# A change to a kernel

A Trainium2 kernel in raw Bass. Each change is traced through the code before it is run; then its result is given, and at the end why.

## The inputs

From the reference program:

~~~python
kernel_name = 'mk_macaron_d2_jaxref_r8_605f00'
~~~

The reference program's inputs, by name, type and shape:

~~~text
L0_attn_X: float32 [16, 512, 128]
L0_attn_W_Q: float32 [8, 128, 16]
L0_attn_W_K: float32 [8, 128, 16]
L0_attn_W_V: float32 [8, 128, 16]
L0_attn_W_G: float32 [128, 128]
L0_attn_W_O: float32 [128, 128]
L0_attn_gn_weight: float32 [128]
L0_attn_gn_bias: float32 [128]
L0_ffn_kernel: float32 [128, 128]
L0_ffn_bias: float32 [128]
L0_ffn_a: float32 [128, 16]
L0_ffn_b: float32 [16, 128]
L1_attn_Wq: float32 [128, 128]
L1_attn_Wk: float32 [128, 128]
L1_attn_Wv: float32 [256, 128]
L1_attn_Wg: float32 [256, 128]
L1_attn_Wo: float32 [128, 256]
L1_attn_gnorm_w: float32 [64]
L1_ffn_w_router: float32 [128]
L1_ffn_W1: float32 [128, 512]
L1_ffn_b1: float32 [512]
L1_ffn_W2: float32 [512, 128]
L1_ffn_b2: float32 [128]
~~~

## The kernel

This version passes the check below. Parts that the changes do not touch are left out, as marked.

~~~python
from contextlib import ExitStack
import numpy as np
import concourse.bass as bass
from concourse import mybir
ALU = mybir.AluOpType
ACT = mybir.ActivationFunctionType
AX = mybir.AxisListType
F32 = mybir.dt.float32
BF16 = mybir.dt.bfloat16
I32 = mybir.dt.int32
P = 128
NB, NT = 16, 4
S = NT * P
G = 2
EPS = 1e-5
H0, E0 = 8, 16
H1, K1, V1 = 4, 32, 64
VF = H1 * V1
FH = 512
NF = FH // P
TOPK = S // 2
REP, ROUNDS = 8, 8
BANK = 512
BK = 96
LN_STEPS = ("stats", "mv", "sq", "ve", "rstd", "xn", "t", "xt")
X0, X1, X2 = 5, 6, 7
class Slot:
    def __init__(self, k, counts, parity, loads=None):
        self.k, self.counts, self.parity = k, counts, parity
        self.loads = loads
    def count(self, d):
        return self.counts[d + 2]
    def batch(self, d):
        return self.k + d
    def buf(self, d):
        return (self.parity + d) % 2
def run_slots(eng, slot, start, loads=False):
    def peeled(k):
        slot(Slot(k, [start + k + d + 1 for d in range(-2, 3)], k % 2, 16 * ((k + 2) // 2 + 1)),
             prepare=k + 1 < NB, score=0 <= k < NB, complete=k >= 1)
# ... lines 41 to 50 left out
def program(nc, x, wq0, wk0, wv0, wg0, wo0, gnw, gnb, kern, bias, fa, fb,
            wq1, wk1, wv1, wg1, wo1, gcol, wr, w1, b1, w2, b2,
            ident_d, tri_d, bd0_d, bd1_d, hm_d, rot0_d, rot1_d, blk_d, rs_d, out):
    with ExitStack() as ctx:
        def sb(name, shape, dt=F32):
            return ctx.enter_context(nc.sbuf_tensor(name, shape, dt))
        def sem(name):
            return ctx.enter_context(nc.semaphore(name))
# ... lines 59 to 90 left out
        x1 = [sb(f"x1_{p}", [P, NT, P]) for p in range(2)]
        gate = [sb(f"gate{p}", [P, NT * VF]) for p in range(2)]
        x2 = sb("x2", [P, NT, P])
        xn = {n: sb(f"xn_{n}", [P, NT, P]) for n in "pc"}
        st6 = {n: sb(f"st6_{n}", [P, NT, 6]) for n in "pc"}
        mv = {n: sb(f"mv_{n}", [P, 5, NT]) for n in "pc"}
        ve = {n: sb(f"ve_{n}", [P, NT]) for n in "pc"}
        rstd = {n: sb(f"rstd_{n}", [P, NT]) for n in "pc"}
        xt = {n: sb(f"xt_{n}", [P, NT, P]) for n in ("p", "c", "r")}
        qkr = sb("qkr", [P, 2, NT, P])
        ra = sb("ra", [P, 2 * S])
# ... lines 102 to 117 left out
        PS = ctx.enter_context(nc.psum_tensor("ps", [P, 8 * BANK], F32))
        def bank(k, a=0, n=BANK):
            return PS[:, k * BANK + a:k * BANK + a + n]
# ... lines 121 to 126 left out
        srep = srep_f.rearrange("p (j b r) -> p j b r", j=NT, b=NB)
        names = [f"{st}_{k}" for st in ("ln_f1", "ln_ret", "ln_f2", "ln_mod") for k in LN_STEPS]
        names += [f"{k}{c}" for k in ("sc", "msk", "h", "act") for c in range(4)]
        names += ["ffn1", "x1", "qk", "v_mm", "vv", "g_mm", "prod", "qkr", "v", "tanh", "gate", "tqk", "qm", "state",
                  "um", "um1", "state_sum", "av0", "av1", "av2", "y", "sq", "var", "gve", "grstd", "yn", "ynw", "ynb",
                  "gy", "tg", "gt", "wo", "x2", "ffn2", "x3", "rprod", "score", "mod", "ystore", "base"]
# ... lines 133 to 135 left out
        def wait(eng, name, count):
            if not isinstance(count, int) or count > 0:
                eng.wait_ge(s[name], count)
        block = ctx.enter_context(nc.Block())
        @block.sync
        def _(sp):
            def load_x(b, p):
                sp.dma_start(xin[p][:], x[bass.ds(b, 1)].rearrange("a (j p) n -> (a p) j n", p=P)) \
                    .then_inc(s[f"x_in{p}"], 16)
            def load(dst, src):
                sp.dma_start(dst, src).then_inc(s["w_load"], 16)
            load_x(0, 0)
            load_x(1, 1)
            with nc.allow_non_contiguous_dma("weights, once"):
# ... lines 150 to 154 left out
                load(brow[0:1, 1, :], b2.rearrange("(a n) -> a n", a=1))
                for n, w in enumerate((wq0, wk0, wv0)):
                    load(w_qkvg[:, n, :].rearrange("p (h e) -> p h e", h=H0), w.rearrange("h p e -> p h e"))
                load(w_qkvg[:, 3, :], wg0)
                load(w_o0[:], wo0)
                load(gnw_b[:], gnw.rearrange("(a n) -> a n", a=1).to_broadcast((P, P)))
                load(gnb_b[:], gnb.rearrange("(a n) -> a n", a=1).to_broadcast((P, P)))
                load(w_qkv1[:, 0:P], wq1)
                load(w_qkv1[:, P:2 * P], wk1)
# ... lines 164 to 178 left out
            def store_x(b):
                sp.dma_start(out[bass.ds(b, 1)].rearrange("a (j p) n -> (a p) j n", p=P),
                             base[:, bass.ds(b * S, S)].rearrange("p (j n) -> p j n", j=NT)).then_inc(s["store"], 16)
# ... lines 182 to 188 left out
        N_LOADS = 30
        @block.tensor
        def _(pe):
            def transpose4(st, src, k, count):
                wait(pe, f"{st}_xn", count)
                for j in range(NT):
                    mm = nc.tensor.transpose(bank(k, j * P, P), src[:, j, :], ident[:])
                mm.then_inc(s[f"{st}_t"], 1)
            def tilewise(out_at, xt_src, w, n, signal=None):
                for j in range(NT):
                    mm = nc.tensor.matmul(out_at(j), xt_src[:, j, :], w, start=True, stop=True,
                                          skip_group_check=True)
                if signal:
                    mm.then_inc(s[signal], 1)
            def ffn(st, src, k, count, signal):
                wait(pe, f"{st}_xt", count)
                nc.tensor.matmul(bank(k), ones_b[:], bias_f[:].rearrange("p j n -> p (j n)"),
                                 start=True, stop=False, skip_group_check=True)
                for j in range(NT):
                    mm = nc.tensor.matmul(bank(k, j * P, P), src[:, j, :], w_ffn[:],
                                          start=False, stop=(j == NT - 1), skip_group_check=True)
                mm.then_inc(s[signal], 1)
            def project_qk(w, signal):
                for q in range(2):
                    for j in range(NT):
                        mm = nc.tensor.matmul(bank(X1 + q, j * P, P), xt["p"][:, j, :], w[q], start=True, stop=True,
                                              skip_group_check=True)
                mm.then_inc(s[signal], 1)
            def transpose_qk(k, count):
                wait(pe, "qkr", count)
                for q in range(2):
                    for j in range(NT):
                        mm = nc.tensor.transpose(bank(k + q, j * P, P), qkr[:, q, j, :], ident[:])
                mm.then_inc(s["tqk"], 1)
            def states(k, width):
                for c in range(NT - 1):
                    mm = nc.tensor.matmul(bank(k, c * width, width), qkr[:, 1, c, :], vv[:, c, 0:width],
                                          start=True, stop=True, skip_group_check=True)
                mm.then_inc(s["state"], 1)
            def scores(c, k, heads):
                for g in range(heads // 4):
                    mm = nc.tensor.matmul(bank(k + g), kt[:, c * P:(c + 1) * P],
                                          qm[:, (c * heads + 4 * g) * P:(c * heads + 4 * g + 4) * P],
                                          start=True, stop=True)
                mm.then_inc(s[f"sc{c}"], 1)
            def attend(a, c, sl, heads):
# ... lines 235 to 242 left out
                for h in range(heads):
                    off = at + (h // 2 * P if a == "b" else 0)
                    mm = nc.tensor.matmul(PS[:, off:off + P], sc[c % 2][:, h * P:(h + 1) * P],
                                          vm[:, (c * heads + h) * P:(c * heads + h + 1) * P],
                                          start=(c == 0 and h == 0), stop=(h == heads - 1),
                                          skip_group_check=True)
                mm.then_inc(s["y"] if c == NT - 1 else s[f"av{c}"], 1)
            def routed_up(f, k):
                nc.tensor.matmul(bank(k), w1_s[:, f, :], xt["r"][:].rearrange("p j n -> p (j n)"),
                                 start=True, stop=True).then_inc(s[f"h{f}"], 1)
            def routed_down(f, count):
                wait(pe, f"act{f}", count)
                if f == 0:
                    nc.tensor.matmul(bank(X0), ones_b[:], bias_2[:].rearrange("p j n -> p (j n)"),
                                     start=True, stop=False, skip_group_check=True)
                for j in range(NT):
                    mm = nc.tensor.matmul(bank(X0, j * P, P), hid[:, f, j * P:(j + 1) * P],
                                          w2_s[:, f, :], start=False, stop=(f == NF - 1 and j == NT - 1),
                                          skip_group_check=True)
                if f == NF - 1:
                    mm.then_inc(s["mod"], 1)
            pe.wait_ge(s["w_load"], 16 * N_LOADS)
            nc.tensor.transpose(PS[0:16, 0:P], fa_s, ident[:]).then_inc(s["w_pe"], 1)
            pe.wait_ge(s["w_act"], 1)
            nc.tensor.matmul(bank(1, 0, P), faT, fb_s, start=True, stop=True).then_inc(s["w_pe"], 1)
            pe.wait_ge(s["w_step"], W_STEPS)
            pe.wait_ge(s["w_pool"], W_POOL)
            def slot_a(sl, prepare, score, complete):
                now, new, old = sl.count(0), sl.count(1), sl.count(-1)
                if score:
                    wait(pe, "qm", now)
                    scores(0, 0, H0)
                if prepare:
                    wait(pe, "ystore", sl.count(-2))
                    transpose4("ln_f1", xn["p"], X0, new)
                if score:
                    wait(pe, "um", now)
                    scores(1, 2, H0)
                if complete:
                    wait(pe, "gy", old)
                    for j in range(NT):
                        mm = nc.tensor.transpose(bank(X1, j * P, P), t2[:, j * P:(j + 1) * P], ident[:])
                    mm.then_inc(s["tg"], 1)
                if prepare:
                    ffn("ln_f1", xt["p"], X2, new, "ffn1")
                if complete:
                    wait(pe, "gt", old)
                    tilewise(lambda j: bank(X0, j * P, P), gt[:, 0, :].rearrange("p (j n) -> p j n", j=NT), w_o0[:],
                             P, "wo")
                if score:
                    attend("a", 0, sl, H0)
                    scores(2, 0, H0)
                    attend("a", 1, sl, H0)
                if prepare:
                    transpose4("ln_ret", xn["p"], X1, new)
                if score:
                    scores(3, 2, H0)
                if complete:
                    transpose4("ln_f2", xn["c"], X2, old)
                if prepare:
                    wait(pe, "ln_ret_xt", new)
                    if complete:
                        wait(pe, "ln_f2_xt", old)
                    project_qk([w_qkvg[:, 0, :], w_qkvg[:, 1, :]], "qk")
                if complete:
                    ffn("ln_f2", xt["c"], X0, old, "ffn2")
                if score:
                    wait(pe, "msk2", now)
                if prepare:
                    for n in range(2):
                        tilewise(lambda j: bank(n, j * P, P), xt["p"], w_qkvg[:, 2 + n, :], P,
                                 "g_mm" if n else "v_mm")
                if score:
                    attend("a", 2, sl, H0)
                    attend("a", 3, sl, H0)
                if prepare:
                    transpose_qk(X1, new)
                    wait(pe, "vv", new)
                    states(2, P)
                if complete:
                    transpose4("ln_mod", xn["c"], X0, old)
                if prepare:
                    wait(pe, "gate", new)
                if complete:
                    wait(pe, "ln_mod_xt", old)
                    for f, k in enumerate((1, 3, 0, 1)):
                        if f == 2 and prepare:
                            wait(pe, "v", new)
                        if f == 3:
                            wait(pe, "act0", old)
                        routed_up(f, k)
                    for f in range(NF):
                        routed_down(f, old)
            def slot_b(sl, prepare, score, complete):
                now, new, old = sl.count(0), sl.count(1), sl.count(-1)
                if score:
                    wait(pe, "qm", now)
                    scores(0, 0, H1)
                    scores(1, 1, H1)
                if prepare:
                    wait(pe, "ystore", sl.count(-2))
                    transpose4("ln_ret", xn["p"], X0, new)
                if complete:
                    wait(pe, "gy", old)
                    if score:
                        wait(pe, "um", now)
                    for k in range(2):
                        for j in range(NT):
                            mm = nc.tensor.transpose(bank(X1 + k, j * P, P),
                                                     t2[:, j * VF + k * P:j * VF + (k + 1) * P], ident[:])
                    mm.then_inc(s["tg"], 1)
                if score:
                    attend("b", 0, sl, H1)
                    scores(2, 2, H1)
                    attend("b", 1, sl, H1)
                if complete:
                    if prepare:
                        wait(pe, "ln_ret_xt", new)
                    else:
                        wait(pe, "ystore", sl.count(-2))
                    wait(pe, "gt", old)
                    for j in range(NT):
                        for k in range(2):
                            mm = nc.tensor.matmul(bank(X0, j * P, P), gt[:, k, j * P:(j + 1) * P], w_o1[:, k, :],
                                                  start=(k == 0), stop=(k == 1), skip_group_check=True)
                    mm.then_inc(s["wo"], 1)
                if prepare:
                    wait(pe, "ln_ret_xt", new)
                    if score and not complete:
                        wait(pe, "um", now)
                    project_qk([w_qkv1[:, 0:P], w_qkv1[:, P:2 * P]], "qk")
                if score:
                    wait(pe, "msk2", now)
                    scores(3, 2, H1)
                if prepare:
                    tilewise(lambda j: bank(j // 2, (j % 2) * VF, VF), xt["p"], w_qkv1[:, 2 * P:], VF, "v_mm")
                if score:
                    attend("b", 2, sl, H1)
                    attend("b", 3, sl, H1)
                if prepare:
                    wait(pe, "prod", new)
                    tilewise(lambda j: bank(X1 + j // 2, (j % 2) * VF, VF), xt["p"], w_g1[:], VF, "g_mm")
                if complete:
                    transpose4("ln_mod", xn["c"], X0, old)
                if prepare:
                    wait(pe, "v", new)
# ... lines 389 to 392 left out
                if prepare:
                    wait(pe, "gate", new)
                if complete:
                    routed_up(1, X1)
                    routed_up(2, X2)
                    wait(pe, "act0", old)
                    routed_up(3, 0)
# ... lines 400 to 411 left out
                    pe.wait_ge(s["k_dve"], n0 + K_HEAD + K_ROUND * r + K_ROUND - 1)
                    nc.tensor.matmul(bank(1, 0, 1), blkb[:], rankb.bitcast(BF16)[:, 0:1],
                                     start=True, stop=True).then_inc(s["k_pe"], 1)
                pe.wait_ge(s["k_dve"], n0 + K_STEPS - 1)
                for j in range(NT):
                    mm = nc.tensor.transpose(bank(0, j * P, P), msk_a[:, j * P:(j + 1) * P], ident[:])
                mm.then_inc(s["k_pe"], 1)
            run_slots(pe, slot_a, 0)
            pe.wait_ge(s["ystore"], NB)
            topk(0)
            pe.wait_ge(s["k_dve"], K_STEPS)
            run_slots(pe, slot_b, NB)
            pe.wait_ge(s["ystore"], 2 * NB)
            topk(K_STEPS)
        @block.scalar
        def _(act):
            def copy_xt(st, dst, k, count):
                wait(act, f"{st}_t", count)
                nc.scalar.copy(dst[:].rearrange("p j n -> p (j n)"), bank(k)).then_inc(s[f"{st}_xt"], 1)
            def hidden(f, k, count):
                wait(act, f"h{f}", count)
                nc.scalar.activation(hid[:, f, :], bank(k), ACT.Gelu_apprx_tanh,
                                     bias=b1_s[:, f:f + 1]).then_inc(s[f"act{f}"], 1)
            def store_y(sl):
                wait(act, "mod", sl.count(-1))
                nc.scalar.copy(yall[:, bass.ds(sl.batch(-1) * S, S)], bank(X0)).then_inc(s["ystore"], 1)
            def masked_q(a, k, h, heads):
                dst = qm[:, 0:NT * heads * P].rearrange("p (j h n) -> p j h n", j=NT, h=heads)[:, :, h, :]
                col = h if a == "a" else H0 + h
                return nc.scalar.activation(dst, bank(k).rearrange("p (j n) -> p j n", j=NT), ACT.Copy,
                                            scale=hm[:, col:col + 1])
            def load(dst, src):
                act.dma_start(dst, src).then_inc(s["w_load"], 16)
            with nc.allow_non_contiguous_dma("weights, once"):
                load(w_o1[:], wo1.rearrange("(k p) n -> p k n", p=P))
                load(gcol_s[:], gcol)
                load(wr_b[:], wr.rearrange("(a n) -> a n", a=1).to_broadcast((P, P)))
                load(w1_s[:].rearrange("p f n -> p (f n)"), w1)
                load(b1_s[:], b1.rearrange("(f p) -> p f", p=P))
                load(w2_s[:], w2.rearrange("(f p) n -> p f n", p=P))
            act.wait_ge(s["w_pool"], 1)
            nc.scalar.activation(gve[:, 0:1], mhalf[:, 0:1], ACT.Gelu_apprx_tanh)
            act.wait_ge(s["w_pe"], 1)
            nc.scalar.copy(faT, PS[0:16, 0:P]).then_inc(s["w_act"], 1)
            act.wait_ge(s["w_load"], 16 * N_LOADS)
            act.wait_ge(s["vm_zero"], 1)
            def slot_a(sl, prepare, score, complete):
                now, new, old = sl.count(0), sl.count(1), sl.count(-1)
                if prepare:
                    copy_xt("ln_f1", xt["p"], X0, new)
                if complete:
                    wait(act, "tg", old)
                    nc.scalar.copy(gt[:, 0, :], bank(X1)).then_inc(s["gt"], 1)
                if prepare:
                    copy_xt("ln_ret", xt["p"], X1, new)
                if complete:
                    copy_xt("ln_f2", xt["c"], X2, old)
                if prepare:
                    wait(act, "v_mm", new)
                    nc.scalar.copy(vv[:, :, 0:P], bank(0).rearrange("p (j n) -> p j n", j=NT)).then_inc(s["vv"], 1)
                    wait(act, "g_mm", new)
                    wait(act, "gate", now)
                    nc.scalar.activation(th[:, 0:S], bank(1), ACT.Tanh, scale=0.5).then_inc(s["tanh"], 1)
                if score:
                    wait(act, "y", now)
                    nc.scalar.activation(sq[:, 0:S], bank(4), ACT.Square).then_inc(s["sq"], 1)
                if prepare:
                    for j in range(NT):
                        blocks = vm[:, j * H0 * P:(j + 1) * H0 * P]
                        dst = bass.AP(blocks.tensor, blocks.offset, [blocks.ap[0], [P + E0, H0], [1, E0]])
                        last = nc.scalar.copy(dst, bank(0, j * P, P).rearrange("p (h e) -> p h e", h=H0))
                    last.then_inc(s["v"], 1)
                if complete:
                    copy_xt("ln_mod", xt["r"], X0, old)
                if prepare:
                    wait(act, "tqk", new)
                    nc.scalar.copy(kt[:], bank(X2))
                    nc.scalar.copy(qt[:], bank(X1))
                    for h in range(2):
                        masked_q("a", X1, h, H0)
                for g in range(4):
                    if complete:
                        hidden(g, (1, 3, 0, 1)[g], old)
                    if prepare:
                        for h in range(2 + g + g // 2, 3 + g + (g + 1) // 2):
                            last = masked_q("a", X1, h, H0)
                        if g == 3:
                            last.then_inc(s["qm"], 1)
                if complete:
                    store_y(sl)
            def slot_b(sl, prepare, score, complete):
                now, new, old = sl.count(0), sl.count(1), sl.count(-1)
                if prepare:
                    copy_xt("ln_ret", xt["p"], X0, new)
                if complete:
                    wait(act, "tg", old)
                    nc.scalar.copy(gt[:].rearrange("p k n -> p (k n)"), PS[:, X1 * BANK:(X2 + 1) * BANK]) \
                        .then_inc(s["gt"], 1)
                if prepare:
                    wait(act, "v_mm", new)
                    nc.scalar.copy(vv[:].rearrange("p j n -> p (j n)"), PS[:, 0:2 * BANK]).then_inc(s["vv"], 1)
                if score:
                    wait(act, "y", now)
                    nc.scalar.activation(sq[:], PS[:, 3 * BANK:5 * BANK], ACT.Square).then_inc(s["sq"], 1)
                if prepare:
                    for j in range(NT):
                        blocks = vm[:, j * H1 * P:(j + 1) * H1 * P]
                        dst = bass.AP(blocks.tensor, blocks.offset, [blocks.ap[0], [2 * P, 2], [P + V1, 2], [1, V1]])
                        last = nc.scalar.copy(dst, bank(j // 2, (j % 2) * VF, VF)
                                              .rearrange("p (a b e) -> p a b e", a=2, b=2))
                    last.then_inc(s["v"], 1)
                if prepare:
                    wait(act, "g_mm", new)
                    wait(act, "gate", now)
                    nc.scalar.activation(th, PS[:, X1 * BANK:(X2 + 1) * BANK], ACT.Tanh, scale=0.5) \
                        .then_inc(s["tanh"], 1)
                if complete:
                    copy_xt("ln_mod", xt["r"], X0, old)
                if prepare:
                    wait(act, "tqk", new)
                    nc.scalar.copy(kt[:], bank(2))
                    nc.scalar.copy(qt[:], bank(1))
                for g in range(4):
                    if prepare:
                        last = masked_q("b", 1, g, H1)
                        if g == 3:
                            last.then_inc(s["qm"], 1)
                    if complete:
                        hidden(g, (0, X1, X2, 0)[g], old)
                if complete:
                    store_y(sl)
            def sigmoid(total):
                act.wait_ge(s["score"], total)
                nc.scalar.activation(wcol[:], scol[:], ACT.Tanh, scale=0.5).then_inc(s["k_act"], 1)
            run_slots(act, slot_a, 0)
            sigmoid(NB)
            act.wait_ge(s["vm_zero"], 2)
            act.wait_ge(s["k_dve"], K_STEPS)
            run_slots(act, slot_b, NB)
# ... lines 551 to 558 left out
        def _(pool):
            def root(st, n, count):
                wait(pool, f"{st}_ve", count)
                nc.gpsimd.tensor_tensor(rstd[n][:], ve[n][:], mhalf[:, 0:NT], ALU.pow).then_inc(s[f"{st}_rstd"], 1)
            def group_root(n, count):
                wait(pool, "gve", count)
                nc.gpsimd.tensor_tensor(grstd[:, 0:n], gve[:, 0:n], mhalf[:, 0:n], ALU.pow) \
                    .then_inc(s["grstd"], 1)
            def sum_states(n, count):
                wait(pool, "um", count)
                nc.gpsimd.tensor_tensor(um[:, 1, 0:n], um[:, 1, 0:n], um[:, 0, 0:n], ALU.add).then_inc(s["um1"], 1)
                wait(pool, "um1", count)
                nc.gpsimd.tensor_tensor(um[:, 2, 0:n], um[:, 2, 0:n], um[:, 1, 0:n], ALU.add) \
                    .then_inc(s["state_sum"], 1)
            def tiles_of(w):
                return w[:].rearrange("p (a n) -> p a n", a=1).to_broadcast((P, NT, P))
            def router_product(st, count):
                wait(pool, f"{st}_xn", count)
                nc.gpsimd.tensor_tensor(rp[:], xn["c"][:], tiles_of(wr_b), ALU.mult).then_inc(s["rprod"], 1)
            nc.gpsimd.memset(mhalf[:], -0.5).then_inc(s["w_pool"], 1)
            nc.gpsimd.memset(ones_b[:], 1.0).then_inc(s["w_pool"], 1)
# ... lines 580 to 585 left out
            def slot_a(sl, prepare, score, complete):
# ... lines 587 to 599 left out
                if complete:
                    root("ln_f2", "c", old)
                    root("ln_mod", "c", old)
                    router_product("ln_mod", old)
                if score:
                    group_root(4 * H0, now)
            def slot_b(sl, prepare, score, complete):
                now, new, old = sl.count(0), sl.count(1), sl.count(-1)
                if prepare:
                    root("ln_ret", "p", new)
                if score:
                    sum_states(VF, now)
                if complete:
                    root("ln_mod", "c", old)
                    router_product("ln_mod", old)
                if score:
                    group_root(4 * H1, now)
# ... lines 617 to 626 left out
        def _(dve):
# ... lines 628 to 644 left out
            def normalise(st, n, src, count):
                wait(dve, f"{st}_rstd", count)
                for j in range(NT):
                    last = nc.vector.tensor_scalar(xn[n][:, j, :], src[:, j, :], mv[n][:, 0, j:j + 1],
                                                   rstd[n][:, j:j + 1], ALU.subtract, ALU.mult)
                last.then_inc(s[f"{st}_xn"], 1)
            def flat(ap):
                return ap.rearrange("p j n -> p (j n)")
            def residual(k, src, dst, done, signal, count):
                wait(dve, done, count)
                nc.vector.tensor_tensor(flat(dst[:]), bank(k), flat(src[:]), ALU.add).then_inc(s[signal], 1)
                wait(dve, signal, count)
            def rotate(count):
                wait(dve, "qk", count)
                qk = PS[:, X1 * BANK:(X2 + 1) * BANK]
                swapped = qk.rearrange("p (m e) -> p m e", e=2)[:, :, ::-1]
                nc.vector.tensor_tensor(ra[:], qk, rot[:, 0], ALU.mult)
                nc.vector.tensor_tensor(rb[:].rearrange("p (m e) -> p m e", e=2), swapped,
                                        rot[:, 1].rearrange("p (m e) -> p m e", e=2), ALU.mult) \
                    .then_inc(s["prod"], 1)
                wait(dve, "prod", count)
                nc.vector.tensor_tensor(qkr[:].rearrange("p q j n -> p (q j n)"), ra[:], rb[:], ALU.add) \
                    .then_inc(s["qkr"], 1)
            def causal(c, k, heads, sl):
                wait(dve, f"sc{c}", sl.count(0))
                if c < 2:
                    wait(dve, "y", sl.count(-1))
                else:
                    wait(dve, f"av{c - 2}", sl.count(0))
                m = tri[:].rearrange("p (a n) -> p a n", a=1).to_broadcast((P, heads, P))
                nc.vector.tensor_tensor(sc[c % 2][:, 0:heads * P].rearrange("p (h n) -> p h n", h=heads),
                                        PS[:, k * BANK:k * BANK + heads * P].rearrange("p (h n) -> p h n", h=heads),
                                        m, ALU.mult).then_inc(s[f"msk{c}"], 1)
            def mask_states(k, width, bd, count):
                wait(dve, "state", count)
                nc.vector.tensor_tensor(um[:, :, 0:width],
                                        PS[:, k * BANK:k * BANK + 3 * width].rearrange("p (c n) -> p c n", c=3),
                                        bd[:].rearrange("p (a n) -> p a n", a=1).to_broadcast((P, 3, width)),
                                        ALU.mult).then_inc(s["um"], 1)
            def keep_base(sl):
                nc.vector.scalar_tensor_tensor(base[:, bass.ds(sl.batch(-1) * S, S)], flat(xn["c"][:]), 0.5,
                                               flat(x2[:]), ALU.mult, ALU.add).then_inc(s["base"], 1)
            def router_sum(sl):
                wait(dve, "rprod", sl.count(-1))
                nc.vector.tensor_reduce(scol[:, bass.ds(sl.batch(-1) * NT, NT)], rp[:], AX.X, ALU.add) \
                    .then_inc(s["score"], 1)
            def head_sums(heads, width, count):
                n = NT * heads
                wait(dve, "sq", count)
                nc.vector.tensor_reduce(gve[:, 0:n], sq[:, 0:n * width].rearrange("p (h e) -> p h e", e=width),
                                        AX.X, ALU.add).then_inc(s["var"], 1)
                wait(dve, "var", count)
                nc.vector.tensor_scalar(gve[:, 0:n], gve[:, 0:n], 1.0 / width, EPS, ALU.mult, ALU.add) \
                    .then_inc(s["gve"], 1)
            def head_norm(k, heads, width, count):
                n = NT * heads
                wait(dve, "grstd", count)
                nc.vector.tensor_tensor(t2[:, 0:n * width].rearrange("p (h e) -> p h e", e=width),
                                        PS[:, k * BANK:k * BANK + n * width].rearrange("p (h e) -> p h e", e=width),
                                        grstd[:, 0:n].rearrange("p (h a) -> p h a", a=1).to_broadcast((P, n, width)),
                                        ALU.mult).then_inc(s["yn"], 1)
            def kept_tiles(sl, d):
                return base[:, bass.ds(sl.batch(d) * S, S)].rearrange("p (j n) -> p j n", j=NT)
            def combine(sl, d, dst, signal):
                for j in range(NT):
                    at = sl.batch(d) * S + j * P
                    last = nc.vector.scalar_tensor_tensor(
                        dst[:, j, :], yall[:, bass.ds(at, P)], wcol[:, bass.ds(sl.batch(d) * NT + j, 1)],
                        base[:, bass.ds(at, P)], ALU.mult, ALU.add)
                last.then_inc(s[signal], 1)
            def ahead(sl):
                return not isinstance(sl.k, int) or sl.k + 2 < NB
            def input_statistics(p, landed, count):
                wait(dve, f"x_in{p}", landed)
                statistics("ln_f1", "p", xin[p], count)
            input_statistics(0, 16, 1)
            steps = [0]
            def step(ins):
                steps[0] += 1
                ins.then_inc(s["w_step"], 1)
                dve.wait_ge(s["w_step"], steps[0])
            dve.wait_ge(s["w_load"], 16 * N_LOADS)
            step(nc.vector.tensor_reduce(amax[:, 0:1], kern_s, AX.X, ALU.max, apply_absolute_value=True))
            dve.wait_ge(s["w_pool"], 4)
            step(nc.vector.tensor_scalar(brow[0:1, 0, :], brow[0:1, 0, :], 0.5, None, ALU.mult))
            for n, dst in enumerate((bias_f, bias_2)):
                src = brow[0:1, n, :]
                for part in range(3):
                    row = dst[32 * part:32 * part + 1, 0, :]
                    step(nc.vector.tensor_copy(row, src))
                    if part < 2:
                        step(nc.vector.tensor_tensor(bres[0:1, n, part, :], src, row, ALU.subtract))
                        src = bres[0:1, n, part, :]
                    for j in range(1, NT):
                        step(nc.vector.tensor_copy(dst[32 * part:32 * part + 1, j, :], row))
            wv = w_qkvg[:, 2, :].rearrange("p (h e) -> p h e", h=H0)
            step(nc.vector.tensor_reduce(vmean[:], wv, AX.X, ALU.add))
            step(nc.vector.tensor_scalar(vmean[:], vmean[:], -1.0 / E0, None, ALU.mult))
            step(nc.vector.tensor_tensor(wv, wv, vmean[:].rearrange("p (h a) -> p h a", a=1)
                                         .to_broadcast((P, H0, E0)), ALU.add))
            step(nc.vector.tensor_scalar(w_o0[:], w_o0[:], 0.5, None, ALU.mult))
            step(nc.vector.tensor_scalar(w_o1[:], w_o1[:], gcol_s[:, 0:1], 0.5, ALU.mult, ALU.mult))
            step(nc.vector.tensor_copy(blkb[:], blk))
            dve.wait_ge(s["w_pool"], 5)
            step(nc.vector.tensor_scalar(amax[:, 2:3], amax[:, 1:2], 1.0 / 7.0, None, ALU.mult))
            step(nc.vector.reciprocal(amax[:, 3:4], amax[:, 2:3]))
            big_round = 1.5 * 2.0 ** 23
            step(nc.vector.tensor_scalar(w_ffn[:], kern_s, amax[:, 3:4], big_round, ALU.mult, ALU.add))
            step(nc.vector.tensor_scalar(w_ffn[:], w_ffn[:], -big_round, 7.0, ALU.add, ALU.min))
            step(nc.vector.tensor_scalar(w_ffn[:], w_ffn[:], -8.0, amax[:, 2:3], ALU.max, ALU.mult))
            dve.wait_ge(s["w_pe"], 2)
            step(nc.vector.tensor_tensor(w_ffn[:], w_ffn[:], bank(1, 0, P), ALU.add))
            step(nc.vector.tensor_scalar(w_ffn[:], w_ffn[:], 0.5, None, ALU.mult))
            assert steps[0] == W_STEPS, steps[0]
            def slot_a(sl, prepare, score, complete):
                now, new, old = sl.count(0), sl.count(1), sl.count(-1)
                xi, x_new, x_old = xin[sl.buf(1)], x1[sl.buf(1)], x1[sl.buf(-1)]
                if complete:
                    head_norm(4, H0, E0, old)
                if prepare:
                    normalise("ln_f1", "p", xi, new)
                if score:
                    causal(0, 0, H0, sl)
                if complete:
                    wait(dve, "ynb", old)
                    nc.vector.tensor_tensor(t2[:, 0:S], t2[:, 0:S], gate[sl.buf(-1)][:, 0:S], ALU.mult) \
                        .then_inc(s["gy"], 1)
                if score:
                    causal(1, 2, H0, sl)
                if complete:
                    residual(X0, x_old, x2, "wo", "x2", old)
                if prepare:
                    residual(X2, xi, x_new, "ffn1", "x1", new)
                    statistics("ln_ret", "p", x_new, new)
                if complete:
                    statistics("ln_f2", "c", x2, old)
                if prepare:
                    normalise("ln_ret", "p", x_new, new)
                if score:
                    causal(2, 0, H0, sl)
                if complete:
                    normalise("ln_f2", "c", x2, old)
                if score:
                    causal(3, 2, H0, sl)
                if complete:
                    residual(X0, x2, x2, "ffn2", "x3", old)
                    statistics("ln_mod", "c", x2, old)
                if prepare:
                    rotate(new)
                if complete:
                    normalise("ln_mod", "c", x2, old)
                if prepare:
                    wait(dve, "tanh", new)
                    nc.vector.scalar_tensor_tensor(gate[sl.buf(1)][:, 0:S], th[:, 0:S], 1.0, bank(1),
                                                   ALU.add, ALU.mult).then_inc(s["gate"], 1)
                if score:
                    head_sums(H0, E0, now)
# ... lines 802 to 810 left out
            def slot_b(sl, prepare, score, complete):
# ... lines 812 to 819 left out
                if complete:
                    residual(X0, kept_tiles(sl, -1), x2, "wo", "x2", old)
                    statistics("ln_mod", "c", x2, old)
                if score:
# ... lines 824 to 828 left out
                if prepare:
                    wait(dve, "tanh", new)
                    nc.vector.scalar_tensor_tensor(gate[sl.buf(1)][:], th, 1.0, PS[:, X1 * BANK:(X2 + 1) * BANK],
                                                   ALU.add, ALU.mult).then_inc(s["gate"], 1)
                if score:
                    head_sums(H1, V1, now)
# ... lines 835 to 844 left out
                if score:
                    head_norm(3, H1, V1, now)
                    wait(dve, "yn", now)
                    nc.vector.tensor_tensor(t2[:], t2[:], gate[sl.buf(0)][:], ALU.mult).then_inc(s["gy"], 1)
                if prepare:
                    mask_states(X1, VF, bd1, new)
            def topk(n0, total, pes, act_done):
                n = [n0]
                def step(ins):
                    n[0] += 1
                    ins.then_inc(s["k_dve"], 1)
                    dve.wait_ge(s["k_dve"], n[0])
                dve.wait_ge(s["score"], total)
                dve.wait_ge(s["ystore"], total)
                step(nc.vector.tensor_copy(srep, scol[:].rearrange("p (b j a) -> p j b a", j=NT, a=1)
                                           .to_broadcast((P, NT, NB, REP))))
                dve.wait_ge(s["k_pe"], pes + 1)
                step(nc.vector.tensor_copy(srow, bank(0)))
                step(nc.vector.tensor_reduce(amax[:, 0:1], srow, AX.X, ALU.max, apply_absolute_value=True))
                step(nc.vector.tensor_scalar(amax[:, 0:1], amax[:, 0:1], 1e-30, None, ALU.max))
                step(nc.vector.tensor_scalar(amax[:, 1:2].bitcast(I32), amax[:, 0:1].bitcast(I32), 0x7f800000, None,
                                             ALU.bitwise_and))
                step(nc.vector.tensor_scalar(amax[:, 1:2], amax[:, 1:2], 2.0, None, ALU.mult))
                step(nc.vector.reciprocal(amax[:, 2:3], amax[:, 1:2]))
                step(nc.vector.tensor_scalar(srow, srow, amax[:, 2:3], None, ALU.mult))
                step(nc.vector.memset(zero, 0.0))
                lo, hi, thr, cnt = amax[:, 0:1], amax[:, 1:2], amax[:, 2:3], amax[:, 3:4]
                step(nc.vector.memset(lo, -1.0))
                assert n[0] - n0 == K_HEAD
                for r in range(ROUNDS):
                    width = 2.0 / REP ** (r + 1)
                    step(nc.vector.tensor_tensor(thr, rs[:, r:r + 1], lo, ALU.add))
                    step(nc.vector.tensor_scalar(msk_a, srow, thr, None, ALU.is_ge, ALU.add, accum_out=cnt))
                    step(nc.vector.tensor_scalar(rankb.bitcast(BF16)[:, 0:1], cnt, float(TOPK), None, ALU.is_ge))
                    dve.wait_ge(s["k_pe"], pes + r + 2)
                    if r == ROUNDS - 1:
                        step(nc.vector.tensor_scalar(hi, bank(1, 0, 1), 1.0, width, ALU.add, ALU.mult))
                        step(nc.vector.tensor_tensor(hi, hi, lo, ALU.add))
                    step(nc.vector.scalar_tensor_tensor(lo, bank(1, 0, 1), width, lo, ALU.mult, ALU.add))
                step(nc.vector.tensor_scalar(msk_a, srow, hi, None, ALU.is_ge, ALU.add, accum_out=cnt))
                step(nc.vector.scalar_tensor_tensor(msk_b, srow, lo, msk_a, ALU.is_ge, ALU.subtract))
                step(nc.vector.tensor_scalar(cnt, cnt, -1.0, float(TOPK), ALU.mult, ALU.add))
                step(nc.vector.tensor_tensor_scan(pre, msk_b, zero, 0.0, ALU.add, ALU.add))
                step(nc.vector.scalar_tensor_tensor(pre, pre, cnt, msk_b, ALU.is_le, ALU.mult))
                step(nc.vector.tensor_tensor(msk_a, msk_a, pre, ALU.add))
                dve.wait_ge(s["k_act"], act_done)
                step(nc.vector.tensor_scalar(wcol[:], wcol[:], 1.0, 0.25, ALU.add, ALU.mult))
                dve.wait_ge(s["k_pe"], pes + ROUNDS + 2)
                w3 = wcol[:].rearrange("p (b j) -> p j b", j=NT)
                m3 = bank(0).rearrange("p (j b r) -> p j b r", j=NT, b=NB)[:, :, :, 0]
                step(nc.vector.tensor_tensor(w3, m3, w3, ALU.mult))
                assert n[0] - n0 == K_STEPS, n[0] - n0
            run_slots(dve, slot_a, 0, loads=True)
            dve.wait_ge(s["base"], NB)
            topk(0, NB, 0, 1)
            dve.wait_ge(s["rot_in"], 16)
            first = Slot(0, [], 0)
            combine(first, 0, kept_tiles(first, 0), "x1")
            dve.wait_ge(s["x1"], NB + 1)
            statistics("ln_ret", "p", kept_tiles(first, 0), NB + 1)
            run_slots(dve, slot_b, NB)
            dve.wait_ge(s["base"], 2 * NB)
            topk(K_STEPS, 2 * NB, ROUNDS + 2, 2)
            with dve.Fori(0, NB // 2) as i:
                even = Slot(i * 2, [], 0)
                combine(even, 0, kept_tiles(even, 0), "out_dve")
W_STEPS = 8 + 1 + 2 * (3 + 2 + 9) + 3 + 3
W_POOL = 5
K_HEAD, K_ROUND = 10, 4
K_STEPS = K_HEAD + ROUNDS * K_ROUND + 2 + 8
def tables():
    f = np.float32
    pos = np.arange(S, dtype=f)
    def lay(t):
        return t.reshape(NT, P, -1).transpose(1, 0, 2)
    def signed(sin):
        out = np.repeat(sin, 2, axis=-1)
        out[..., 0::2] *= -1
        return out
    half = E0 // 2
    vec = ((np.arange(0, E0, 2, dtype=f) + f(0.4 * E0)) / f(1.4 * E0)).astype(np.float64)
    inv = f(1) / (f(10000) ** (np.arange(half, dtype=f) / f(half)))
    ang = (pos[:, None] * inv[None, :]).astype(np.float64)
    gam = (f(1) - np.exp(np.linspace(np.log(1 / 32), np.log(1 / 64), H0).astype(f))).astype(np.float64)
    mid = pos.astype(np.float64) - S / 2
    r0 = np.zeros((2, S, 2, H0, E0))
    for q, sign in ((0, 1.0), (1, -1.0)):
        size = vec[None, None, :] ** (sign * mid[:, None, None] / 64) * gam[None, :, None] ** (sign * mid[:, None, None])
        r0[0, :, q] = np.repeat(np.cos(ang)[:, None, :] * size, 2, axis=-1)
        r0[1, :, q] = signed(np.sin(ang)[:, None, :] * size)
    inv = f(1) / (f(10000) ** (np.arange(0, K1, 2, dtype=f) / f(K1)))
    ang = (pos[:, None] * inv[None, :]).astype(np.float64)
    gam = 1.0 - 2.0 ** (-5.0 - np.arange(H1))
    r1 = np.zeros((2, S, 2, H1, K1))
    for q, sign in ((0, 1.0), (1, -1.0)):
        size = gam[None, :, None] ** (sign * mid[:, None, None]) * (K1 ** -0.5 if q == 0 else 1.0)
        r1[0, :, q] = np.repeat(np.cos(ang)[:, None, :] * size, 2, axis=-1)
        r1[1, :, q] = signed(np.sin(ang)[:, None, :] * size)
    def rot(r):
        return np.stack([lay(r[a, :, q].reshape(S, P)) for a in range(2) for q in range(2)], axis=1).reshape(P, -1).astype(f)
    i = np.arange(P)
    return {
        "ident": np.eye(P, dtype=f),
        "tri": (i[:, None] <= i[None, :]).astype(f),
        "bd0": (i[:, None] // E0 == i[None, :] // E0).astype(f),
        "bd1": (i[:, None] // K1 == np.arange(VF)[None, :] // V1).astype(f),
        "hm": np.concatenate([i[:, None] // E0 == np.arange(H0), i[:, None] // K1 == np.arange(H1)], axis=1).astype(f),
        "rot0": rot(r0), "rot1": rot(r1),
        "blk": (i[:, None] // REP == i[None, :] // REP).astype(f),
        "rs": ((i % REP + 1)[:, None] * 2.0 / REP ** np.arange(1, ROUNDS + 1)[None, :]).astype(f),
    }
def kernel(**inputs):
    import concourse.bacc as _bacc
    from concourse.bass_utils import run_bass_kernel_spmd as _run
    a = {k: np.ascontiguousarray(v) for k, v in inputs.items()}
    def paired(w):
        return np.ascontiguousarray(w.reshape(H1, 2, K1 // 2, P).transpose(3, 0, 2, 1).reshape(P, P))
    arrays = {
        "x": a["L0_attn_X"], "wq0": a["L0_attn_W_Q"], "wk0": a["L0_attn_W_K"], "wv0": a["L0_attn_W_V"],
        "wg0": a["L0_attn_W_G"], "wo0": a["L0_attn_W_O"], "gnw": a["L0_attn_gn_weight"], "gnb": a["L0_attn_gn_bias"],
        "kern": a["L0_ffn_kernel"], "bias": a["L0_ffn_bias"], "fa": a["L0_ffn_a"], "fb": a["L0_ffn_b"],
        "wq1": paired(a["L1_attn_Wq"]), "wk1": paired(a["L1_attn_Wk"]),
        "wv1": np.ascontiguousarray(a["L1_attn_Wv"].T), "wg1": np.ascontiguousarray(a["L1_attn_Wg"].T),
        "wo1": np.ascontiguousarray(a["L1_attn_Wo"].T),
        "gcol": np.ascontiguousarray(np.tile(a["L1_attn_gnorm_w"], P // V1).reshape(P, 1)),
# ... lines 970 to 974 left out
    for name, v in arrays.items():
        maps[f"in_{name}"] = v
        args.append(nc.dram_tensor(f"in_{name}", v.shape, mybir.dt.from_np(v.dtype), kind="ExternalInput").ap())
    args.append(nc.dram_tensor("out_x", a["L0_attn_X"].shape, F32, kind="ExternalOutput").ap())
# ... lines 979 to 982 left out
~~~

## The check

Each version is built for the chip and then run in the instruction-level simulator with its race detector on. The run must end, and the outputs must be finite and agree with the reference within bounds. A version can fail by a data race, a semaphore race, a deadlock, NaN or inf, wrong values, a read of memory that it has not written, or a refusal by the build. The simulator fills memory that was never written with NaN and refuses most reads of bytes that still belong to an earlier tile.

## Change 1, to the kernel above

~~~diff
--- before.py
+++ after.py
@@ -298,11 +298,9 @@
                 if score:
                     scores(3, 2, H0)
                 if complete:
-                    transpose4("ln_f2", xn["c"], X2, old)
+                    transpose4("ln_f2", xn["c"], X0, old)
                 if prepare:
                     wait(pe, "ln_ret_xt", new)
-                    if complete:
-                        wait(pe, "ln_f2_xt", old)
                     project_qk([w_qkvg[:, 0, :], w_qkvg[:, 1, :]], "qk")
                 if complete:
                     ffn("ln_f2", xt["c"], X0, old, "ffn2")
@@ -321,13 +319,13 @@
                     states(2, P)
                 if complete:
                     transpose4("ln_mod", xn["c"], X0, old)
-                if prepare:
-                    wait(pe, "gate", new)
                 if complete:
                     wait(pe, "ln_mod_xt", old)
-                    for f, k in enumerate((1, 3, 0, 1)):
+                    for f, k in enumerate((3, 0, 1, 3)):
+                        if f == 1 and prepare:
+                            wait(pe, "v", new)
                         if f == 2 and prepare:
-                            wait(pe, "v", new)
+                            wait(pe, "gate", new)
                         if f == 3:
                             wait(pe, "act0", old)
                         routed_up(f, k)
@@ -465,7 +463,7 @@
                 if prepare:
                     copy_xt("ln_ret", xt["p"], X1, new)
                 if complete:
-                    copy_xt("ln_f2", xt["c"], X2, old)
+                    copy_xt("ln_f2", xt["c"], X0, old)
                 if prepare:
                     wait(act, "v_mm", new)
                     nc.scalar.copy(vv[:, :, 0:P], bank(0).rearrange("p (j n) -> p j n", j=NT)).then_inc(s["vv"], 1)
@@ -491,7 +489,7 @@
                         masked_q("a", X1, h, H0)
                 for g in range(4):
                     if complete:
-                        hidden(g, (1, 3, 0, 1)[g], old)
+                        hidden(g, (3, 0, 1, 3)[g], old)
                     if prepare:
                         for h in range(2 + g + g // 2, 3 + g + (g + 1) // 2):
                             last = masked_q("a", X1, h, H0)
@@ -735,8 +733,8 @@
                     if part < 2:
                         step(nc.vector.tensor_tensor(bres[0:1, n, part, :], src, row, ALU.subtract))
                         src = bres[0:1, n, part, :]
-                    for j in range(1, NT):
-                        step(nc.vector.tensor_copy(dst[32 * part:32 * part + 1, j, :], row))
+                    step(nc.vector.tensor_copy(dst[32 * part:32 * part + 1, 1:NT, :],
+                                               dst[32 * part:32 * part + 1, 0:1, :].to_broadcast((1, NT - 1, P))))
             wv = w_qkvg[:, 2, :].rearrange("p (h e) -> p h e", h=H0)
             step(nc.vector.tensor_reduce(vmean[:], wv, AX.X, ALU.add))
             step(nc.vector.tensor_scalar(vmean[:], vmean[:], -1.0 / E0, None, ALU.mult))
@@ -908,7 +906,7 @@
             with dve.Fori(0, NB // 2) as i:
                 even = Slot(i * 2, [], 0)
                 combine(even, 0, kept_tiles(even, 0), "out_dve")
-W_STEPS = 8 + 1 + 2 * (3 + 2 + 9) + 3 + 3
+W_STEPS = 8 + 1 + 2 * (3 + 2 + 3) + 3 + 3
 W_POOL = 5
 K_HEAD, K_ROUND = 10, 4
 K_STEPS = K_HEAD + ROUNDS * K_ROUND + 2 + 8
~~~

### Trace

1. The hunks in order.
   - PE `slot_a`: the `ln_f2` transposes move from X2 (bank 7) to X0 (bank 5), and `wait(pe, "ln_f2_xt", old)` before `project_qk` goes.
   - PE `slot_a` tail: `wait(pe, "gate", new)` under `if prepare` goes. The `routed_up` banks become (3, 0, 1, 3), with `v` awaited at f=1 and `gate` at f=2.
   - ACT `slot_a`: `copy_xt("ln_f2", ...)` reads X0.
   - ACT `slot_a`: `hidden` reads banks (3, 0, 1, 3).
   - DVE setup: three row copies become one broadcast copy into `dst[..., 1:NT, :]`.
   - `W_STEPS`: the 9 becomes 3.

2. Is X0 free when the `ln_f2` transposes write it? It holds the `wo` product, read by `residual(X0, x_old, x2, "wo", "x2", old)`, which ends with `wait(dve, signal, count)`. The statistics and `normalise("ln_f2", ...)` come after that on DVE, and `transpose4` begins with `wait(pe, "ln_f2_xn", count)`. The residual has therefore read X0 first. ACT then copies X0 and increments `ln_f2_xt`; `ffn` opens with `wait(pe, f"{st}_xt", count)` before it writes X0. Both directions are covered, and the ACT bank number agrees with the PE one.

3. Does `project_qk` still need the removed `ln_f2_xt` wait? It writes X1 and X2. X2 now last holds `ffn1`, read by `residual(X2, xi, x_new, "ffn1", "x1", new)`. `ln_ret` is normalised from that result, transposed into X1 and copied by ACT, and `wait(pe, "ln_ret_xt", new)` stands before `project_qk`. That one wait covers the reader of X2 and the reader of X1. The first wait removal leaves nothing open.

4. The `routed_up` banks with prepare and complete both true, for example k=5.
   - f=0 writes bank 3. It last held `scores(3, 2, H0)`, read by DVE `causal(3, 2, ...)`. PE has passed `ln_mod_xn`, posted by a later DVE instruction; the Trainium skill's PSUM page calls the VectorE queue strict FIFO. The wait lines of `attend` are left out. `states(2, P)` spans 3*128 = 384 columns, so it stays in bank 2.
   - f=1 writes bank 0 after `wait(pe, "v", new)`; ACT's `vv` copy and four `vm` copies precede that increment.
   - f=2 writes bank 1 after `wait(pe, "gate", new)`; the gate op itself waits for `tanh`, so both readers are done.
   - f=3 reuses bank 3 after `act0`, and `hidden(0)` read bank 3.
   - `routed_down` waits for act3, so the next slot's writes of bank 3 are ordered.

5. The same with prepare false. At k=15, score and complete hold: bank 0 and bank 1 last held `scores(2, 0, H0)`, and `wait(pe, "msk2", now)` covers its reader. At k=16 only complete holds, and no scores or projections of that slot lie in these banks. No deadlock shows either: ACT posts `v` and `tanh` ahead of its `ln_mod` copy, and DVE posts `gate` without needing any `h` value.

6. The remaining combination is prepare true, complete false. `peeled` gives `complete=k >= 1` and `prepare=k + 1 < NB`, so k=-1 and k=0 are of this kind; the call list is partly left out, but batch 0 can only be prepared by k=-1. The old wait was under `if prepare` alone and ran there. The new one is inside `if complete`, in the `for f, k` loop. Slots -1 and 0 thus execute no `gate` wait on PE.

7. What does that wait protect? In slot -1, PE writes `g_mm` into bank 1, ACT runs `activation(th[:, 0:S], bank(1), ACT.Tanh, ...)`, and DVE then runs the gate op, `scalar_tensor_tensor(gate[...], th, 1.0, bank(1), ...)`, reading bank 1. PE goes on to slot 0: `wait(pe, "qm", now)` with now=1, then `scores(0, 0, H0)`. With heads=8, `range(heads // 4)` gives g=0 and 1, so it writes banks 0 and 1.

8. Could qm=1 imply gate=1? ACT posts `qm` after the `vm` copies, `wait(act, "tqk", new)`, the `kt` and `qt` copies and eight `masked_q`. Its only gate wait in slot -1 is `wait(act, "gate", now)` with now=0, which `wait` skips for integers not above 0. `tqk` comes from PE after `qkr`, which DVE posts in `rotate(new)`, ahead of the gate op. So the chain to qm=1 carries DVE progress only up to `qkr`, plus ACT's own tanh. The gate op is not in it.

9. Could another PE wait close it? After `g_mm`, slot -1 has `wait(pe, "qkr", 1)` and `wait(pe, "vv", 1)`; neither follows the gate op. `um` is awaited only before `scores(1, 2, H0)`, after bank 1 has been written. Nothing closes slot -1. For slot 0 into slot 1, PE waits for qm=2, while ACT's `wait(act, "gate", now)` asks only for 1, so the second gate read is equally loose. From slot 1 on, f=2 supplies the wait.

10. What kind of fault is it? DVE reads bank 1 over all partitions while PE may write the same 512 columns. The Trainium skill's PSUM page says a TensorE write and a VectorE read on one bank and quadrant at once raise a collision, and asks for a semaphore guard by bank. ACT's many copies may make the gate op finish earlier in time, but that is timing, not order.

11. The broadcast copy: per part there is one row copy, one broadcast copy, and two subtractions over three parts, so 3 + 3 + 2 = 8 steps for each of two rows, as `2 * (3 + 2 + 3)` states. Source row 0 was written and waited for through `step`; destination rows 1 to 3 do not overlap it. Start partitions 0, 32 and 64 are the same for source and destination, and the shapes are both (1, 3, 128). The operand is sound.

12. Weighing: the bank moves, the `ln_f2_xt` removal and the broadcast hold up. The lost `gate` wait in slots -1 and 0 leaves the gate op's read of bank 1 unordered with the next slot's `scores(0, 0, H0)`. The missing order holds on every schedule, and a race detector should meet it at slot 0, before any value could differ. The forecast is a data race.

Verdict before the run: it fails with a data race (chance of passing: 10 in 100).

### Result

The version failed with a data race.

~~~text
PsumBankConflict: PSUM bank conflict (core 0): PE WRITE(ps) and the earlier DVE READ(ps) both use PSUM bank 1, partitions 0-31, and nothing orders them: the earlier instruction is DVE instruction #64 and engine PE is only synchronized with DVE instructions through #63.
Prior Instruction I-2857 : DVE TensorScalarPtr wait:S[tanh]>=1 out=[dt.float32@gate0_set:[[1024, 128], [1, 512]]] in=[dt.float32@hid_set+1024:[[2048, 128], [1, 512]], 1, dt.float32@ps_set+512:[[4096, 128], [1, 512]]] op0=AluOpType.add reverse0=False op1=AluOpType.mult reverse1=False apply_transpose=False is_tensor_scalar_addr=False is_scalar_tensor_tensor=True is_tensor_tensor_scan=False negate_second_output=False  update:S[gate]++1
Current Instruction I-201 :  PE Matmult out=[dt.float32@ps_set+512:[[4096, 128], [1, 512]]] in=[dt.float32@qm_set+512:[[4096, 128], [1, 512]], dt.float32@kt_set:[[512, 128], [1, 128]]] start_tensor_calc=True stop_tensor_calc=True tile_size=(128, 128) tile_position=(0, 0)  update:S[sc0]++1
~~~

## Trying a fix

Step 9 found it: in bank 1, PE I-201, the g=1 matmul of `scores(0, 0, H0)`, meets DVE #64, the gate op, while PE is synchronized only through #63. Slots -1 and 0 need the `gate` wait; slots with `complete` get it at f=2.

~~~diff
--- before.py
+++ after.py
@@ -320,4 +320,6 @@
                 if complete:
                     transpose4("ln_mod", xn["c"], X0, old)
+                if prepare and not complete:
+                    wait(pe, "gate", new)
                 if complete:
                     wait(pe, "ln_mod_xt", old)
~~~

Slots -1 and 0 now pass their gate op on PE before the next `scores(0, 0, H0)` writes bank 1. The wait cannot close a cycle: DVE needs only `tanh` and earlier work, already issued by then. Slots with `complete` keep the later wait at f=2. The remaining risk is a second fault in the moved banks, where some `attend` waits and the slot call list are not printed; the printed orderings there hold. Chance of passing: 91 in 100.

The patched version passed the check.

The run confirms the added wait and shows no second fault in the simulator; the patched version was not run on a chip. It cures the fault: PE now waits for the gate op in slots -1 and 0. It gives up only the chance for the g=0 matmul, which writes bank 0, to precede that op. `wait(pe, "gate", now)` after the `qm` wait in `slot_a` would also serve.

## Why change 1 failed

Before the change, `wait(pe, "gate", new)` under `if prepare` ran in each preparing slot, with or without `complete`. The deciding rule is in the message, and the Trainium skill's PSUM page supports it: a TensorE write and a VectorE read in one bank and quadrant at once collide and can return wrong data. The hazard is real on a chip; whether the two would overlap there is timing (not run).

The trace in hindsight. The forecast was right. Steps 6 to 9 decided it: the missing slots, the unguarded bank 1, and the search for another wait.

The recounts hold: eight `masked_q` (2 + 1 + 2 + 1 + 2), `new` = 1 at k=-1, and 3 + 3 + 2 = 8 steps for each bias row.

The result confirms the pair for slot -1. Step 9's second pair, slot 0 into slot 1, was not reached by the failing run; it rests partly on `attend` and `run_slots`, which are partly left out. The patched version restores the wait in slot 0 as well. Its pass agrees with steps 2 to 5 and 11 in the simulator, though no run tested those hunks alone.

To carry over. When a wait moves from one condition to a narrower one in a software pipeline, list every slot, in the prologue or elsewhere, where the old condition held and the new one does not. For each, look for another chain of waits that covers the accesses the old wait guarded, such as the last read of a PSUM bank that a later slot writes.
